# A change to a kernel

A Trainium2 kernel in raw Bass. Each change is traced through the code before it is run; then its result is given, and at the end why.

## The inputs

From the reference program:

~~~python
kernel_name = 'mk_gnn_ffn_d2_gnn_r8_33c9d3'
~~~

The reference program's inputs, by name, type and shape:

~~~text
x: float32 [6250, 256]
src: int32 [106250]
dst: int32 [106250]
L0_gnn_W1: float32 [256, 256]
L0_gnn_b1: float32 [256]
L0_gnn_W2: float32 [256, 256]
L0_gnn_b2: float32 [256]
L0_gnn_prelu_a: float32 []
L0_ffn_W_ih: float32 [1024, 256]
L0_ffn_W_hh: float32 [1024, 256]
L0_ffn_b_ih: float32 [1024]
L0_ffn_b_hh: float32 [1024]
L0_ffn_W_lin: float32 [2, 256]
L0_ffn_b_lin: float32 [2]
L0_ffn_fw_att: float32 [1, 256]
L0_ffn_bw_att: float32 [1, 256]
L1_gnn_W: float32 [8, 256, 32]
L1_gnn_a: float32 [8, 64]
L1_ffn_router_w1: float32 [256, 128]
L1_ffn_router_b1: float32 [128]
L1_ffn_router_w2: float32 [128, 6]
L1_ffn_router_b2: float32 [6]
L1_ffn_expert_w1: float32 [6, 256, 256]
L1_ffn_expert_b1: float32 [6, 256]
L1_ffn_expert_w2: float32 [6, 256, 256]
L1_ffn_expert_b2: float32 [6, 256]
L1_ffn_expert_w3: float32 [6, 256, 256]
L1_ffn_expert_b3: float32 [6, 256]
~~~

## The kernel

This version passes the check below. Parts that the changes do not touch are left out, as marked.

~~~python
from contextlib import ExitStack
import concourse.bass as bass
from concourse import mybir
F32 = mybir.dt.float32
I32 = mybir.dt.int32
ALU = mybir.AluOpType
ACT = mybir.ActivationFunctionType
AX = mybir.AxisListType
P = 128
N = 6250
D = 256
NB = 49
NP_ = NB * P
# ... lines 14 to 16 left out
E = 106250
TIT = 16
JT = 8
NIT = 52
NT = NIT * TIT
NJ = NT // JT
EP = NT * P
H8 = 8
C = 125
L = 50
BIG = 1.0e30
# ... lines 28 to 43 left out
    def sb(self, name, shape, dt=F32):
        return self.ctx.enter_context(self.nc.sbuf_tensor(name, shape, dt))
    def ps(self, name, shape, dt=F32):
        return self.ctx.enter_context(self.nc.psum_tensor(name, shape, dt))
    def sem(self, name):
        Mem.semaphores.append(self.nc.alloc_semaphore(name=name))
        return Mem.semaphores[-1]
# ... lines 51 to 56 left out
def stage_constants(nc, cst, io):
    with ExitStack() as ctx:
# ... lines 59 to 74 left out
        def _(sp):
            sp.dma_start(dst_i[:], io["dstT"]).then_inc(loaded, 16)
            for name, view in cst["loads"]:
                sp.dma_start(cst[name][:], view).then_inc(loaded, 16)
            sp.wait_ge(loaded, 16 * (1 + len(cst["loads"])))
        @block.gpsimd
        def _(pool):
            pool.iota(ii[:], [[1, P]], base=0, channel_multiplier=0).then_inc(iota_ok, 1)
            pool.iota(own_i[:], [[1, 1]], base=0, channel_multiplier=1).then_inc(iota_ok, 1)
            pool.memset(cst["ident"][:], 0.0).then_inc(zeroed, 1)
# ... lines 85 to 92 left out
        def _(dve):
            dve.memset(cst["ones"][:], 1.0).then_inc(v, 1)
            dve.memset(cst["rel"][:, :, NT:NT + 2], 0.0).then_inc(v, 1)
            dve.wait_ge(iota_ok, 2)
            dve.tensor_copy(cst["iota"][:], ii[:]).then_inc(v, 1)
            dve.wait_ge(loaded, 16 * (1 + len(cst["loads"])))
            dve.tensor_copy(cst["first"][:, 0, :], dst_i[0:1, :]).then_inc(v, 1)
            dve.tensor_copy(cst["first"][:, 1, 0:NJ], dst_i[0:1, :].rearrange("p (g k) -> p g k", k=JT)[:, :, 0:1]
                            .rearrange("p g k -> p (g k)")).then_inc(v, 1)
# ... lines 102 to 106 left out
            dve.tensor_tensor(cst["rel"][:, 1, 0:NT].rearrange("p (g k) -> p g k", k=JT),
                              dst_f[:].rearrange("p (g k) -> p g k", k=JT),
                              ps[:, 2, 0:NJ].unsqueeze(2).to_broadcast([P, NJ, JT]), ALU.subtract).then_inc(v, 1)
# ... lines 110 to 119 left out
            dve.tensor_scalar(many[:], many[:], float(NP_), None, ALU.mult).then_inc(run_v, 1)
# ... lines 121 to 145 left out
            dve.tensor_copy(cst["window"][:], fixed[:]).then_inc(v, 1)
        @block.tensor
        def _(pe):
# ... lines 149 to 152 left out
            pe.matmul(ps[:, 2, 0:NJ], cst["ones"][0:1, :], heads, start=True, stop=True).then_inc(bc, 1)
def narrow_or_wide(cst, eng, program):
    for flag, joint in ((0, JT), (1, 1)):
        other_case = eng.value_load(cst["wide"][0:1, flag:flag + 1], min_val=0, max_val=1)
        with eng.If(other_case < 1):
# ... lines 158 to 164 stand in the diff
    ROUNDS = NT // RT
    turns = kind != "edge"
    firsts_of = {"edge": 0, "mid": 2, "last": 2}[kind]
    with ExitStack() as ctx:
        m = Mem(nc, ctx)
        rows = m.sb(f"{name}_rows", [P, RT, W])
        onehot = m.sb(f"{name}_onehot", [P, OG, JT, P])
        sel = m.sb(f"{name}_sel", [P, OG, P])
        raw = [m.sb(f"{name}_raw{b}", [P, W]) for b in range(4)]
        x = [m.sb(f"{name}_x{b}", [P, D]) for b in range(2)]
        low, inv = m.sb(f"{name}_low", [P, D]), m.sb(f"{name}_inv", [P, 1])
        window = [m.sb(f"{name}_window{b}", [P, 3, P]) for b in range(2)]
        part = [m.ps(f"{name}_part{b}", [P, 512]) for b in range(4)]
        fixed = m.ps(f"{name}_fixed", [P, 512])
        iota = fixed[:, 0:P]
        if bias is not None:
            bias_row, bias = bias, fixed[:, P:P + D]
        if turns:
            psT = [m.ps(f"{name}_psT{b}", [P, 512]) for b in range(2)]
        if kind == "mid":
# ... lines 185 to 191 stand in the diff
            at_node = [m.sb(f"{name}_at_node{b}", [P, 2, D]) for b in range(2)]
            row = [m.sb(f"{name}_row{b}", [P, D]) for b in range(2)]
            st, mv = m.sb(f"{name}_st", [P, 6]), m.sb(f"{name}_mv", [P, 2])
            var, std, rstd = (m.sb(f"{name}_{n}", [P, 1]) for n in ("var", "std", "rstd"))
        rows_in = [m.sem(f"{name}_rows_in{i}") for i in range(RT // G4)]
        summed, group_done, raw_ready = m.sem(f"{name}_summed"), m.sem(f"{name}_group_done"), m.sem(f"{name}_raw_ready")
        held = m.sem(f"{name}_held")
        onehot_ready, cleared = m.sem(f"{name}_onehot_ready"), m.sem(f"{name}_cleared")
        v, inverting, scaled = m.sem(f"{name}_v"), m.sem(f"{name}_inverting"), m.sem(f"{name}_scaled")
        ready, stored = m.sem(f"{name}_ready"), m.sem(f"{name}_stored")
# ... lines 202 to 204 left out
        std_in, std_ready, x1_ready = m.sem(f"{name}_std_in"), m.sem(f"{name}_std_ready"), m.sem(f"{name}_x1_ready")
        issue = m.sem(f"{name}_issue")
        alone_ready, alone_added, copied = (m.sem(f"{name}_{n}") for n in ("alone_ready", "alone_added", "copied"))
        deg_in, deg_turned, deg_v = m.sem(f"{name}_deg_in"), m.sem(f"{name}_deg_turned"), m.sem(f"{name}_deg_v")
        filled, fill_stored = m.sem(f"{name}_filled"), m.sem(f"{name}_fill_stored")
# ... lines 210 to 215 stand in the diff
        @block.sync
        def _(sp):
            sp.sem_inc(stored, 2 * per_store)
            if kind == "last":
                first = windows(mybir.EngineType.SP, 0, 2)
# ... lines 221 to 230 stand in the diff
                        sp.wait_ge(made_out, g + 3)
                    if kind == "last":
                        sp.wait_ge(x1_ready, g + 1)
                    sp.wait_ge(stored, per_store * g + 2 * per_store)
# ... lines 235 to 255 stand in the diff
        @block.scalar
        def _(act):
            act.sem_inc(raw_ready, 4)
            act.sem_inc(turned_out, 2)
# ... lines 260 to 269 stand in the diff
                    act.wait_ge(made, k + 1)
                if kind == "last":
                    act.wait_ge(turned_out, k + 2)
                act.sem_inc(issue, 1)
                put = turned_x[b][:] if kind == "mid" else acc[:, 0:2, bass.ds(at, P)]
                act.activation(put, psT[b][:, 0:D].rearrange("p (k n) -> p k n", k=2), ACT.Copy).then_inc(turned_out, 1)
            def copy_made(k, b):
                act.wait_ge(made, k + 3)
# ... lines 278 to 287 stand in the diff
                    if turns and not (opening and u < 2):
                        copy_turned(g - 2, u % 2, first and first[u - 2 if opening else u])
                    if kind == "mid" and not (opening and u < 3):
                        copy_made(g - 3, (u + 1) % 2)
                    act.wait_ge(group_done, g + 1)
                    act.wait_ge(scaled, g + 1)
# ... lines 294 to 314 stand in the diff
            dve.tensor_copy(iota, cst["iota"][:]).then_inc(held, 1)
            if bias is not None:
                dve.tensor_copy(bias, bias_row[:]).then_inc(held, 1)
            dve.wait_ge(held, 1 if bias is None else 2)
# ... lines 319 to 326 left out
                dve.tensor_tensor_scan(upto[:], cst["ones"][:, 0:NB], total[:], 0.0, ALU.mult, ALU.add
                                       ).then_inc(deg_v, 1)
# ... lines 329 to 334 left out
            def finish(g, u):
                b = u % 2
                at = [0]
                def link(ins):
                    at[0] += 1
                    ins.then_inc(v, 1)
                    dve.wait_ge(v, NV * g + at[0])
# ... lines 342 to 359 stand in the diff
                    dve.wait_ge(node_in[b], 16 * g + 32 - 16 * b)
                    link(dve.tensor_tensor(x[b][:], x[b][:], at_node[b][:, 1, :], ALU.add))
                link(dve.tensor_scalar(low[:], x[b][:], 0.0, cst["slope"][:, 0:1], ALU.min, ALU.mult))
                bent = dve.scalar_tensor_tensor(out=x[b][:], in0=x[b][:], scalar=0.0, in1=low[:], op0=ALU.max,
                                                op1=ALU.add)
                if kind == "mid":
# ... lines 366 to 385 left out
            def one_group(g, u):
# ... lines 387 to 389 left out
                dve.tensor_copy(sel[:, u % OG, 0:1], cst["shared"][:, bass.ds(g, 1)]).then_inc(onehot_ready, 1)
            def groups_of_tiles():
                dve.memset(rows[:, :, D:D + 1], 1.0).then_inc(cleared, 1)
# ... lines 393 to 398 left out
                def round_of(i, last):
                    for u in range(RG):
                        g = RG * i + u
                        if not last or u + LA < RG:
                            dve.wait_ge(raw_ready, g + LA + 1)
                            one_group(g + LA, u + LA)
                        finish(g, u)
# ... lines 406 to 408 left out
            def tiles_alone():
# ... lines 410 to 412 left out
                with dve.Fori(0, NT // 4) as i:
                    first = nc.values_load_multi_w_load_instructions(
                        cst["first"][0:1, 0, bass.ds(4 * i, 4)], engines=[mybir.EngineType.DVE], min_val=0,
                        max_val=NP_ - 1)[1]
                    for u in range(4):
# ... lines 418 to 421 left out
                        dve.wait_ge(summed, RT + 1 + t)
# ... lines 423 to 425 left out
                dve.wait_ge(alone_added, NT + 4)
                with dve.Fori(0, NJ // 4) as i:
                    first = windows(mybir.EngineType.DVE, 4 * i, 4)
                    for u in range(4):
                        g = 4 * i + u
                        dve.wait_ge(raw_ready, g + 3)
                        if kind == "last":
                            dve.wait_ge(turned_out, g + 1)
                        dve.tensor_copy(window[u % 2][:], acc[:, :, bass.ds(first[u], P)]).then_inc(copied, 1)
# ... lines 435 to 440 left out
        def _(pe):
            pe.sem_inc(summed, RT)
            pe.sem_inc(turned, 2)
            pe.sem_inc(made, 2)
            def count_starts():
                pe.wait_ge(deg_in, 16)
                pe.transpose(psT[0][:, 0:NB], by_block[:], cst["ident"][0:NB, 0:NB]).then_inc(deg_turned, 1)
# ... lines 448 to 451 left out
            def turn(g, b):
# ... lines 453 to 455 left out
                for k in range(2):
                    ins = pe.transpose(psT[b][:, k * P:(k + 1) * P], frm[:, k * P:(k + 1) * P], cst["ident"][:])
                ins.then_inc(turned, 1)
            def make(g, b):
                pe.wait_ge(turned_out, g + 3)
                pe.wait_ge(made_out, g + 2)
# ... lines 462 to 467 stand in the diff
                if turns and not (opening and u < 2) and not (isinstance(g, int) and g == NJ + 2):
                    turn(g - 2, u % 2)
            def groups_of_tiles():
                pe.wait_ge(cleared, 2)
                if kind == "mid":
                    count_starts()
                pe.wait_ge(rows_in[0], 16 * G4)
                pe.wait_ge(onehot_ready, 2)
                pe.matmul(part[0][:, 0:D + 1], sel[:, 0, :], rows[:, 0, 0:D + 1], start=True, stop=False)
                def round_of(i, opening=False, ending=False):
                    for u in range(RG):
# ... lines 479 to 490 stand in the diff
                        ins.then_inc(group_done, 1)
                        if not (ending and u == RG - 1):
                            pe.wait_ge(onehot_ready, 2 * g + 4)
                            pe.wait_ge(raw_ready, g + 2)
                            pe.matmul(part[(u + 1) % 4][:, 0:D + 1], sel[:, (u + 1) % OG, :], rows[:, t, 0:D + 1],
                                      start=True, stop=False).then_inc(summed, 1)
# ... lines 497 to 499 left out
                round_of(ROUNDS - 1, ending=True)
                for g in range(NJ, NJ + 3):
                    make_and_turn(g, g % RG)
            def tiles_alone():
                if kind == "mid":
                    count_starts()
# ... lines 506 to 512 stand in the diff
                            lhs = rows[:, t, k * P:(k + 1) * P] if k < 2 else cst["ones"][:]
                            ins = pe.matmul(part[t % 4][:, k * P:(k + 1) * P], lhs, onehot[:, t % 4, 0, :], start=True,
                                            stop=True)
                        ins.then_inc(summed, 1)
                def round_of(i, opening):
                    for u in range(RG):
                        g = RG * i + u
                        make_and_turn(g, u, opening)
                        pe.wait_ge(copied, g + 1)
# ... lines 522 to 529 stand in the diff
                    round_of(i, False)
                for g in range(NJ, NJ + 3):
                    make_and_turn(g, g % RG)
            for flag, program in ((0, groups_of_tiles), (1, tiles_alone)):
                other_case = pe.value_load(cst["wide"][0:1, flag:flag + 1], min_val=0, max_val=1)
# ... lines 535 to 543 left out
def stage_nodes(nc, cst, name, make, steps, loads=(), norm=True, keep=None, keep_row=False, hT=None, hT_add=None, proj=None,
                outs=(), rows_too=None, starts=None):
    turns = proj is not None
    with ExitStack() as ctx:
# ... lines 548 to 575 left out
        stored = [m.sem(f"{name}_stored{u}") for u in range(2)]
# ... lines 577 to 582 left out
        def load(eng, g, u):
            for i, src in enumerate(loads):
                eng.dma_start(bufs[u][i][:], batch(src, g)).then_inc(loaded[u], 16)
        @block.sync
        def _(sp):
            for u in range(2):
                sp.sem_inc(kept[u], 16)
                sp.sem_inc(rows_kept[u], 16)
                sp.sem_inc(stored[u], 16)
            if starts is not None:
                load(sp, 0, 0)
            def body(g, u, n):
# ... lines 595 to 599 left out
                if proj is not None:
                    sp.wait_ge(prod_out, BG * g + BG + 1)
                    for dram, a, b in outs:
                        sp.dma_start(batch(dram, g), y[u][:, :, a:b]).then_inc(stored[u], 16)
# ... lines 604 to 612 left out
            for u, count in ((0, NG - NG // 2), (1, NG // 2)):
# ... lines 614 to 617 left out
                if proj is not None:
                    sp.wait_ge(stored[u], 16 * no * count + 16)
# ... lines 620 to 638 left out
        def _(dve):
            dve.sem_inc(v, V0)
            def body(g, u, n):
                at = [0]
                def link(ins):
                    at[0] += 1
                    ins.then_inc(v, 1)
                    dve.wait_ge(v, V0 + nv * g + at[0])
                if loads:
                    dve.wait_ge(loaded[u], 16 * len(loads) * n + 16 * len(loads))
# ... lines 649 to 674 left out
        def _(act):
            act.sem_inc(turn_out, 1)
            act.sem_inc(prod_out, 1)
            def fix(g, u):
                act.wait_ge(hturned, g + 1)
                for k in range(2):
                    ins = act.activation(hfix[u][:, k, :], hT[:, k, bass.ds(g * BC, BC)], ACT.Identity,
                                         bias=hT_add[:, k:k + 1])
# ... lines 683 to 685 left out
            def body(g, u, n):
# ... lines 687 to 691 left out
                for b in range(BG + 1 if turns else 0):
# ... lines 693 to 698 left out
                    if b > 0 and proj is not None:
                        act.wait_ge(prod, BG * g + b + 1)
                        if b == 1:
                            act.wait_ge(stored[u], 16 * no * n + 16)
# ... lines 703 to 746 left out
def stage_load(nc, name, pairs):
    with ExitStack() as ctx:
# ... lines 749 to 751 left out
        def _(sp):
            for to, view in pairs:
                sp.dma_start(to if isinstance(to, bass.AP) else to[:], view).then_inc(done, 16)
# ... lines 755 to 761 left out
def stage_lstm_inputs(nc, cst, io, xT, mem):
    with ExitStack() as ctx:
        m = Mem(nc, ctx)
        bih, bhh = m.sb("bih", [P, 8]), m.sb("bhh", [P, 8])
        w_in, placed, summed = m.sem("xp_w_in"), m.sem("xp_placed"), m.sem("xp_summed")
# ... lines 767 to 769 left out
        def _(sp):
            sp.dma_start(bih[:], io["b_ih"]).then_inc(w_in, 16)
            sp.dma_start(bhh[:], io["b_hh"]).then_inc(w_in, 16)
            sp.dma_start(mem["wih"][:], rows2(io["WihT"])).then_inc(w_in, 16)
            sp.dma_start(mem["whh"][:], rows2(io["WhhT"])).then_inc(w_in, 16)
            sp.wait_ge(w_in, 64)
        @block.vector
        def _(dve):
            dve.memset(mem["nxt"][:], 0.0).then_inc(summed, 1)
            dve.tensor_copy(mem["xs"][:, 0], by_chunk[:, 0]).then_inc(placed, 1)
            dve.wait_ge(w_in, 64)
            dve.tensor_tensor(mem["gate_bias"][:], bih[:], bhh[:], ALU.add).then_inc(summed, 1)
            dve.wait_ge(placed, 2)
            dve.wait_ge(summed, 2)
        @block.scalar
        def _(act):
            act.activation(mem["xs"][:, 1], by_chunk[:, 1], ACT.Copy).then_inc(placed, 1)
            act.wait_ge(placed, 2)
def stage_sweeps(nc, cst, mem, name, sweeps, skip=0, unless=None, blanks=None):
# ... lines 789 to 791 left out
    with ExitStack() as ctx:
# ... lines 793 to 825 left out
        def _(pe):
# ... lines 827 to 834 left out
            def program():
                with pe.Fori(0, sweeps) as w:
                    with pe.Fori(0, LS // 2) as r:
                        for u in range(2):
                            from_inputs(2 * (r + R0) + u, u)
                            pe.wait_ge(h_ready[0], w * (LS + 1) + 2 * r + u + 1)
                            for half in range(2):
                                for q, gate in enumerate(GATES):
                                    col = gate * D + half * P
                                    pe.matmul(ps[u][half][:, q * C:(q + 1) * C], whh[:, 0, col:col + P], h[:, 0, :],
                                              start=False, stop=False, skip_group_check=True)
                            pe.wait_ge(h_ready[1], w * (LS + 1) + 2 * r + u + 1)
                            for half in range(2):
                                for q, gate in enumerate(GATES):
                                    col = gate * D + half * P
                                    ins = pe.matmul(ps[u][half][:, q * C:(q + 1) * C], whh[:, 1, col:col + P],
                                                    h[:, 1, :], start=False, stop=(q == 3), skip_group_check=True)
                                ins.then_inc(gates[half], 1)
                pe.wait_ge(judged, 2)
                pe.transpose(ps_far[0:1, :], far[:, 0:1], cst["ident"][:]).then_inc(far_turned, 1)
            only_if_needed(pe, program)
        @block.scalar
        def _(act):
            def program():
                with act.Fori(0, sweeps) as w:
                    with act.Fori(0, LS // 2) as r:
                        for u in range(2):
                            s = w * LS + 2 * r + u
                            for k in range(2):
                                act.wait_ge(gates[k], s + 1)
                                for q in (0, 1, 3, 2):
                                    to = qc[:, k, 0:C] if q == 3 else gs[:, k, q * C:(q + 1) * C]
                                    act.activation(to, ps[u][k][:, q * C:(q + 1) * C],
                                                   ACT.Tanh if q == 3 else ACT.Sigmoid,
                                                   bias=gate_bias[:, 4 * k + q:4 * k + q + 1]).then_inc(acted[k], 1)
                            for k in range(2):
                                act.wait_ge(c_ready[k], s + 1)
                                act.activation(tc[k][:], qc[:, k, C:2 * C], ACT.Tanh).then_inc(tc_ready[k], 1)
            only_if_needed(act, program)
        @block.gpsimd
        def _(pool):
            def program():
                hs = hist[:, :, 0:N].rearrange("p k (c s) -> p k s c", s=L)
                for k in range(2):
                    pool.sem_inc(noted[k], 1)
                with pool.Fori(0, sweeps) as w:
                    with pool.Fori(0, LS) as s:
                        for k in range(2):
                            pool.wait_ge(h_ready[k], w * (LS + 1) + s + 2)
                            pool.tensor_copy(hs[:, k, bass.ds(s + skip, 1), :].rearrange("p a c -> p (a c)"), h[:, k, :]
                                             ).then_inc(noted[k], 1)
            only_if_needed(pool, program)
        @block.vector
        def _(dve):
            def program():
                with dve.Fori(0, sweeps) as w:
                    dve.tensor_copy(start[:], nxt[:]).then_inc(loaded, 1)
                    dve.tensor_copy(qc[:, :, C:2 * C], nxt[:, 2:4, :]).then_inc(loaded, 1)
                    for k in range(2):
                        dve.wait_ge(noted[k], w * LS + 1)
                        dve.tensor_copy(h[:, k, :], nxt[:, k, :]).then_inc(h_ready[k], 1)
                    with dve.Fori(0, LS // 2) as r:
                        for u in range(2):
                            s = w * LS + 2 * r + u
                            for k in range(2):
                                dve.wait_ge(acted[k], 4 * s + 3)
                                dve.tensor_tensor(pr[k][:], gs[:, k, 0:2 * C], qc[:, k, :], ALU.mult
                                                  ).then_inc(mixed[k], 1)
                                dve.wait_ge(mixed[k], s + 1)
                                dve.tensor_tensor(qc[:, k, C:2 * C], pr[k][:, 0:C], pr[k][:, C:2 * C], ALU.add
                                                  ).then_inc(c_ready[k], 1)
                            for k in range(2):
                                dve.wait_ge(acted[k], 4 * s + 4)
                                dve.wait_ge(tc_ready[k], s + 1)
                                dve.wait_ge(noted[k], s + 1)
                                dve.tensor_tensor(h[:, k, :], gs[:, k, 2 * C:3 * C], tc[k][:], ALU.mult
                                                  ).then_inc(h_ready[k], 1)
                    for k in range(2):
                        dve.wait_ge(h_ready[k], w * (LS + 1) + LS + 1)
                        dve.wait_ge(c_ready[k], w * LS + LS)
                    for k in range(2):
                        dve.tensor_copy(nxt[:, k, 1:C], h[:, k, 0:C - 1]).then_inc(shifted, 1)
                        dve.tensor_copy(nxt[:, 2 + k, 1:C], qc[:, k, C:2 * C - 1]).then_inc(shifted, 1)
                    dve.wait_ge(shifted, 4 * w + 4)
                dve.tensor_tensor(dif[:], nxt[:], start[:], ALU.subtract).then_inc(loaded, 1)
                dve.wait_ge(loaded, 2 * sweeps + 1)
                dve.tensor_tensor(dif[:], dif[:], dif[:], ALU.mult).then_inc(judged, 1)
                dve.wait_ge(judged, 1)
                dve.tensor_reduce(far[:, 0:1], dif[:].rearrange("p k c -> p (k c)"), AX.X, ALU.max).then_inc(judged, 1)
                dve.wait_ge(far_turned, 1)
                dve.tensor_reduce(far[0:1, 1:2], ps_far[0:1, :], AX.X, ALU.max).then_inc(judged, 1)
                dve.wait_ge(judged, 3)
                dve.tensor_scalar(mem["settled"][:], far[0:1, 1:2], SETTLED * SETTLED, None, ALU.is_le
                                  ).then_inc(judged, 1)
            only_if_needed(dve, program)
def stage_gated_sums(nc, cst, io, hist, tail, proj):
    TC = 500
    NC_ = 13
    with ExitStack() as ctx:
# ... lines 934 to 937 left out
        wt, at = m.sb("hs_wt", [D // H8, H8, D]), m.sb("hs_at", [D // H8, 2, H8])
# ... lines 939 to 946 left out
        summed, less_ready, h2_ready = m.sem("gs_summed"), m.sem("gs_less_ready"), m.sem("gs_h2_ready")
# ... lines 948 to 952 left out
        def _(sp):
            for to, frm in ((wl, io["W_lin"]), (bl, io["b_lin"].to_broadcast([P, 2])), (fw, io["fw"]), (bw, io["bw"])):
                sp.dma_start(to[:], frm).then_inc(w_in, 16)
            sp.dma_start(wt[:], io["headWT"]).then_inc(heads_in, 16)
            sp.dma_start(at[:], io["headA"]).then_inc(heads_in, 16)
            sp.dma_start(proj[:, :, 0:D], rows2(io["headW"])).then_inc(heads_in, 16)
# ... lines 959 to 980 left out
        def _(act):
# ... lines 982 to 990 left out
            for i in range(NC_):
# ... lines 992 to 997 left out
                for k in range(2):
                    ins = act.activation(less[i % 2][:, k, 0:n], gate[i % 2][:, 0:n], ACT.Identity,
                                         scale=nfw[:, k:k + 1], bias=two[:, 0:1])
                ins.then_inc(less_ready, 1)
            act.wait_ge(heads_made, 1)
            act.activation(proj[:, :, D:D + 2 * H8], ps_head[:], ACT.Copy).then_inc(ended, 1)
# ... lines 1004 to 1073 left out
def stage_attention(nc, cst, io, table, x2, to, acc):
    G4, RB, RO, GI = 4, 4, 16, TIT // JT
    AHEAD = RB * TIT
    W = D + H8
    GE = JT * P
    with ExitStack() as ctx:
        m = Mem(nc, ctx)
        rows = m.sb("at_rows", [P, RB * TIT, W])
# ... lines 1082 to 1096 left out
        last = m.sb("at_last", [1, H8, 1])
# ... lines 1098 to 1101 left out
        onehot = m.sb("at_onehot", [P, RO, P])
        cuts = onehot[0:NJ].rearrange("g (k c) e -> g k (c e)", c=2)
        sel = m.sb("at_sel", [P, 4, P])
        raw = [m.sb(f"at_raw{b}", [P, W]) for b in range(2)]
        faded_raw = m.sb("at_faded_raw", [P, W])
        inv = m.sb("at_inv", [P, H8])
        x = [m.sb(f"at_x{b}", [P, D]) for b in range(2)]
        x2_row = [m.sb(f"at_x2_row{b}", [P, D]) for b in range(2)]
        part = [m.ps(f"at_part{i}", [P, 512]) for i in range(4)]
# ... lines 1111 to 1120 left out
        rows_in = [m.sem(f"at_rows_in{i}") for i in range(RB)]
# ... lines 1122 to 1127 left out
        summed, group_done, copied = m.sem("at_summed"), m.sem("at_group_done"), m.sem("at_copied")
        cleared, finishing = m.sem("at_cleared"), m.sem("at_finishing")
        x2_in = [m.sem(f"at_x2_in{b}") for b in range(2)]
        x_ready, stored = m.sem("at_x_ready"), m.sem("at_stored")
        forth_done, faded, added = m.sem("at_forth_done"), m.sem("at_faded"), m.sem("at_added")
        spread_out, scaled = m.sem("at_spread_out"), m.sem("at_scaled")
        block_turned = m.sem("at_block_turned")
        issue = m.sem("at_issue")
        block = ctx.enter_context(nc.Block())
        NV, ENDS, CARRIES, TURNS = 21, (2, 12), (9, 16), 6
        NF, FILL_ENDS, FILL_CARRY = 3, 12, 15
        def tiles_in_groups(eng, program, alone_rounds=0):
# ... lines 1140 to 1146 left out
        def windows(at, n):
            return nc.values_load_multi_w_load_instructions(cst["window"][0:1, bass.ds(at, n)],
                                                            engines=[mybir.EngineType.SP], min_val=0, max_val=NP_)[1]
        @block.sync
        def _(sp):
# ... lines 1152 to 1179 left out
            def program(n, u, left):
                if left == 3:
                    load(n + 3, (u + 1) % 2)
                first = windows(GI * n, 2 * GI if left else GI)
                for k in range(GI):
                    g = GI * n + k
                    sp.wait_ge(x_ready, g + 1)
                    sp.wait_ge(stored, 16 * g + 32)
                    sp.dma_start(to[bass.ds(first[k], P), :], x[k][:]).then_inc(stored, 16)
                    if left:
                        sp.dma_start(x2_row[k][:], x2[bass.ds(first[GI + k], P), :]).then_inc(x2_in[k], 16)
            tiles_in_groups(sp, program)
            sp.wait_ge(stored, 16 * NJ + 32)
            def ending(joint):
# ... lines 1194 to 1218 left out
        def _(act):
# ... lines 1220 to 1246 left out
            def program(joint):
                def copy_out(n, u, k):
                    g = GI * n + k
                    act.wait_ge(group_done, g + 1)
                    act.wait_ge(scaled, 3 * g + 3)
                    act.sem_inc(issue, 1)
                    act.activation(raw[k][:], part[(GI * u + k) % 4][:, 0:W], ACT.Copy).then_inc(copied, 1)
                def group(n, u, left):
                    for t in range(TIT):
                        if left:
                            prepare(n + 1, (u + 1) % RB, TIT + t)
                        if left >= 2:
                            prepare(n + 2, (u + 2) % RB, t)
                        if joint > 1 and t % JT == JT - 1:
                            copy_out(n, u, t // JT)
                tiles_in_groups(act, group)
            narrow_or_wide(cst, act, program)
        @block.vector
        def _(dve):
# ... lines 1266 to 1270 left out
                def link(ins):
                    mark(ins)
                    dve.wait_ge(f, at[0])
# ... lines 1274 to 1327 left out
                def link(ins):
                    mark(ins)
                    dve.wait_ge(v, NV * n + at[0] + 2)
# ... lines 1331 to 1387 left out
            def program(joint):
                alone = joint == 1
# ... lines 1390 to 1456 left out
                def group(n, u, left):
                    for t in range(TIT):
# ... lines 1459 to 1465 left out
                        if alone:
                            if t % 4 == 0:
                                first = nc.values_load_multi_w_load_instructions(
                                    cst["first"][0:1, 0, bass.ds(TIT * n + t, 4)], engines=[mybir.EngineType.DVE],
                                    min_val=0, max_val=NP_ - 1)[1]
# ... lines 1471 to 1497 left out
        def _(pe):
# ... lines 1499 to 1548 left out
            def program(joint):
                alone = joint == 1
# ... lines 1551 to 1603 left out
def stage_route(nc, cst, io, x3, xs_d, plan, weights):
    NF = 4
    with ExitStack() as ctx:
# ... lines 1607 to 1639 left out
        def _(sp):
            for to, frm in ((rw1, rows2(io["rw1"])), (rb1, io["rb1"]), (rw2, io["rw2"]), (rb2, io["rb2"].to_broadcast([P, NEXP]))):
                sp.dma_start(to[:], frm).then_inc(w_in, 16)
            for g in range(NG):
# ... lines 1644 to 1648 left out
                sp.dma_start(f[g % NF][0][:, :, 0:D], blocks_of(x3[0:NP_, :])[g]).then_inc(f_in[g % NF], 16)
# ... lines 1650 to 1662 left out
        def _(act):
# ... lines 1664 to 1686 left out
            def double(g):
                act.wait_ge(f_ready, g + 1)
                act.activation(f[g % NF][1][:, :, 0:D], f[g % NF][0][:, :, 0:D], ACT.Copy).then_inc(doubled, 1)
# ... lines 1690 to 1705 left out
        def _(pe):
# ... lines 1707 to 1735 left out
            def rank(g):
# ... lines 1737 to 1741 left out
                pe.matmul(psc[:, 1, :], cst["ones"][:], flat, start=True, stop=True).then_inc(ranked, 1)
# ... lines 1743 to 1753 left out
        def _(dve):
# ... lines 1755 to 1758 left out
            def measure(g):
                rows = f[g % NF][0]
# ... lines 1761 to 1771 left out
            def scale(g):
                rows = f[g % NF][0]
# ... lines 1774 to 1791 left out
                def link(ins):
                    mark(ins)
                    dve.wait_ge(v, NV * g + at[0] + 1)
# ... lines 1795 to 1861 left out
            step(dve.tensor_tensor_scan(upto[:], cst["ones"][0:1, 0:NEXP], nt[:], 0.0, ALU.mult, ALU.add))
# ... lines 1863 to 1888 left out
def stage_experts(nc, cst, xs_d, plan, allw, out):
    with ExitStack() as ctx:
# ... lines 1891 to 1895 left out
        ids = [m.sb(f"ex_ids{u}", [P, 2], I32) for u in range(2)]
# ... lines 1897 to 1906 left out
        added, issue = [m.sem(f"ex_added{u}") for u in range(2)], m.sem("ex_issue")
        block = ctx.enter_context(nc.Block())
        def load_plan(name, eng_type, at, n, top):
            return nc.values_load_multi_w_load_instructions(plan[name][0:1, bass.ds(at, n)], engines=[eng_type],
                                                            min_val=0, max_val=top)[1]
        @block.sync
        def _(sp):
# ... lines 1914 to 1919 left out
            with sp.Fori(0, STEPS // NX) as i:
                first = load_plan("row", mybir.EngineType.SP, NX * i + NX, NX, NEXP * REG)
                for u in range(NX):
                    sp.wait_ge(gated, NX * i + u + 1)
                    sp.sem_inc(issue, 1)
                    sp.wait_ge(turned, NX * i + u + 1)
                    sp.sem_inc(issue, 1)
# ... lines 1927 to 1932 left out
        def _(pool):
            def add(s, u, even=None, odd=None):
                pool.wait_ge(y_ready, s + 3)
                pool.sem_inc(issue, 1)
                if even is not None:
                    pool.wait_ge(added[0], even)
                    pool.sem_inc(issue, 1)
                    pool.wait_ge(added[1], odd)
                    pool.sem_inc(issue, 1)
# ... lines 1942 to 1954 left out
        def _(act):
# ... lines 1956 to 1958 left out
            def take(s, u):
                act.wait_ge(turned, s + 1)
                act.wait_ge(l1, s + 1)
                act.sem_inc(issue, 1)
                act.activation(xT[u][:], psT[u][:], ACT.Copy).then_inc(xT_ready, 1)
            def bend(s, u, ps, to, made, ready, used, col):
                act.wait_ge(used, s + 1)
                act.wait_ge(made, s + 3)
                act.sem_inc(issue, 1)
                for half in range(2):
                    act.activation(to[u][:, half, :], ps[u][:, half, :], ACT.Relu,
                                   bias=cur[u][:, col + half:col + half + 1]).then_inc(ready, 1)
# ... lines 1971 to 1979 left out
        def _(dve):
# ... lines 1981 to 1996 left out
            def steps_of(i):
                e = load_plan("expert", mybir.EngineType.DVE, NX * i + 1, NX + 1, NEXP - 1)
                for q in range(NX):
# ... lines 2000 to 2003 left out
                    if not (isinstance(i, int) and i == 0 and q < 2):
                        dve.wait_ge(added[u], 32 * (NX // 2 * i + q // 2))
                        dve.sem_inc(issue, 1)
# ... lines 2007 to 2062 left out
def build(nc, io, out):
    def dram(name, shape, dt=F32):
        return nc.dram_tensor(name, shape, dt, kind="Internal").ap()
    Mem.semaphores = []
    with ExitStack() as ctx:
        m = Mem(nc, ctx)
        cst = {
            "ident": m.sb("ident", [P, P]), "before": m.sb("before", [P, P]), "iota": m.sb("iota", [P, P]), "ones": m.sb("ones", [P, P]),
            "rel": m.sb("rel", [P, 2, NT + 2]), "first": m.sb("first", [1, 2, NT], I32),
            "wide": m.sb("wide", [1, 2], I32),
            "sel": m.sb("sel", [P, NJ]), "shared": m.sb("shared", [P, NJ]), "window": m.sb("window", [1, NJ], I32), "ids": m.sb("ids", [P, NT], I32),
            "own_p": m.sb("own_p", [P, 1]), "by_tile": m.sb("by_tile", [1, REG // T2]),
# ... lines 2075 to 2081 stand in the diff
        x2_d, xs_d = dram("x2_d", (NP_ + P, D)), dram("xs_d", (XR, RW))
        deg_d = dram("deg_d", (NP_ + P, 1))
        with ExitStack() as lctx:
            acc = Mem(nc, lctx).sb("acc", [P, 3, NP_ + P])
            hist = acc[:, 0:2, 0:NP_]
# ... lines 2087 to 2140 left out
def layout(z):
    import numpy as np
    a = {k: np.asarray(v) for k, v in z.items()}
    src = np.concatenate([a["src"], np.zeros(EP - E, np.int32)]).reshape(NT, P)
# ... lines 2145 to 2148 left out
    half_cols = lambda v: np.ascontiguousarray(v.reshape(-1, P).T)
    flat = dst.reshape(-1)
    ringed = np.concatenate([[-1], flat, [-1]]).astype(np.int32)
    groups = np.stack([ringed[j * JT * P:(j + 1) * JT * P + 2] for j in range(NJ)])
    halves = lambda w: np.ascontiguousarray(w.reshape(NEXP, 2, P, D).transpose(2, 0, 1, 3))
    cols2 = lambda b: np.ascontiguousarray(b.reshape(NEXP, 2, P).transpose(2, 0, 1))
# ... lines 2155 to 2160 stand in the diff
        "WihT": np.ascontiguousarray(a["L0_ffn_W_ih"].T), "WhhT": np.ascontiguousarray(a["L0_ffn_W_hh"].T),
        "b_ih": gate_cols(a["L0_ffn_b_ih"]), "b_hh": gate_cols(a["L0_ffn_b_hh"]),
        "W_lin": np.ascontiguousarray(a["L0_ffn_W_lin"].reshape(2, 2, P).transpose(2, 1, 0)),
        "b_lin": row(a["L0_ffn_b_lin"]), "fw": half_cols(a["L0_ffn_fw_att"]), "bw": half_cols(a["L0_ffn_bw_att"]),
        "dst_groups": groups, "headW": np.ascontiguousarray(a["L1_gnn_W"].transpose(1, 0, 2).reshape(D, D)),
# ... lines 2166 to 2174 left out
def kernel(**inputs):
# ... lines 2176 to 2180 left out
    io = {k: nc.dram_tensor(f"in_{k}", a.shape, mybir.dt.from_np(a.dtype), kind="ExternalInput").ap()
# ... lines 2182 to 2186 left out
~~~

## The check

Each version is built for the chip and then run in the instruction-level simulator with its race detector on. The run must end, and the outputs must be finite and agree with the reference within bounds. A version can fail by a data race, a semaphore race, a deadlock, NaN or inf, wrong values, a read of memory that it has not written, or a refusal by the build. The simulator fills memory that was never written with NaN and refuses most reads of bytes that still belong to an earlier tile.

## Change 1, to the kernel above

~~~diff
--- before.py
+++ after.py
@@ -158,7 +158,7 @@
             program(joint)
 def stage_row_pass(nc, cst, name, kind, table, to, degrees=None, w=None, bias=None, own=None, acc=None):
     G4 = 8
-    RT = 2 * TIT
+    RT = 4 * TIT
     RG = RT // JT
     OG, LA = 4, 3
     W = D + 4
@@ -185,7 +185,7 @@
             turned_x = [m.sb(f"{name}_xT{b}", [P, 2, P]) for b in range(2)]
             psY = m.ps(f"{name}_psY", [P, 512])
             y = [m.sb(f"{name}_y{b}", [P, D]) for b in range(2)]
-            fill = m.sb(f"{name}_fill", [P, NT * H8])
+            fill = m.sb(f"{name}_fill", [P, NT // 2])
             by_block = m.sb(f"{name}_by_block", [NB, P])
             deg, total, upto, none = (m.sb(f"{name}_{n}", [P, NB]) for n in ("deg", "total", "upto", "none"))
         if kind == "last":
@@ -210,6 +210,25 @@
         block = ctx.enter_context(nc.Block())
         per_store = 32 if degrees is not None and kind == "edge" else 16
         NV = {"edge": 2, "mid": 4, "last": 10}[kind]
+        row_in = [m.sem(f"{name}_row_in{q}") for q in range(2)]
+        BY_SP, SP_ROWS, ACT_ROWS = 84, 12, 8
+        SP_LAG = 3 if kind == "mid" else 1
+        def load_rows(eng, eng_type, q, i, at, n):
+            src = nc.values_load_multi_w_load_instructions(cst["row_ids"][0:1, bass.ds(P * i + at, n)],
+                                                           engines=[eng_type], min_val=0, max_val=NP_ - 1)[1]
+            for k in range(n):
+                eng.dma_start(rows[at + k:at + k + 1, RT - 1, 0:D], table[bass.ds(src[k], 1), :]
+                              ).then_inc(row_in[q], 16)
+        def sp_rows(sp, i, c):
+            if SP_ROWS * c < BY_SP:
+                if c == 0 and not (isinstance(i, int) and i == 0):
+                    sp.wait_ge(group_done, RG * i)
+                    sp.sem_inc(issue, 1)
+                load_rows(sp, mybir.EngineType.SP, 0, i, SP_ROWS * c, SP_ROWS)
+        def act_rows(act, i, c):
+            at = BY_SP + ACT_ROWS * c
+            if at < P:
+                load_rows(act, mybir.EngineType.Activation, 1, i, at, min(ACT_ROWS, P - at))
         def windows(eng_type, at, n):
             return nc.values_load_multi_w_load_instructions(cst["window"][0:1, bass.ds(at, n)], engines=[eng_type],
                                                             min_val=0, max_val=NP_)[1]
@@ -221,10 +240,13 @@
                 for b in range(2):
                     for c in range(2):
                         sp.dma_start(at_node[b][:, c, :], own[c][bass.ds(first[b], P), :]).then_inc(node_in[b], 16)
-            def round_of(i, last):
+            def round_of(i, last, alone):
                 first = windows(mybir.EngineType.SP, RG * i, RG if last else RG + firsts_of)
                 for u in range(RG):
                     g, b = RG * i + u, u % 2
+                    ahead = (u + SP_LAG) // RG
+                    if not alone and not (last and ahead):
+                        sp_rows(sp, i + ahead, (u + SP_LAG) % RG)
                     if kind == "edge":
                         sp.wait_ge(scaled, g + 5)
                     if kind == "mid":
@@ -235,21 +257,37 @@
                     frm = y[b] if kind == "mid" else x[b]
                     sp.dma_start(to[bass.ds(first[u], P), :], frm[:]).then_inc(stored, 16)
                     if per_store == 32:
-                        sp.dma_start(degrees[bass.ds(first[u], P), :], raw[u][:, D:D + 1]).then_inc(stored, 16)
+                        sp.dma_start(degrees[bass.ds(first[u], P), :], raw[u % 4][:, D:D + 1]).then_inc(stored, 16)
                     if kind == "last" and not (last and u >= RG - 2):
                         for c in range(2):
                             sp.dma_start(at_node[b][:, c, :], own[c][bass.ds(first[u + 2], P), :]
                                          ).then_inc(node_in[b], 16)
-            with sp.Fori(0, ROUNDS - 1) as i:
-                round_of(i, False)
-            round_of(ROUNDS - 1, True)
-            sp.wait_ge(stored, per_store * (NJ + 2))
+            def program(joint):
+                alone = joint == 1
+                if alone:
+                    with sp.Fori(0, ROUNDS) as i:
+                        sp.wait_ge(summed, RT * i + RT)
+                        for c in range(RG):
+                            sp_rows_alone(i, c)
+                else:
+                    for c in range(SP_LAG):
+                        sp_rows(sp, 0, c)
+                with sp.Fori(0, ROUNDS - 1) as i:
+                    round_of(i, False, alone)
+                round_of(ROUNDS - 1, True, alone)
+                sp.wait_ge(stored, per_store * (NJ + 2))
+            def sp_rows_alone(i, c):
+                if SP_ROWS * c < BY_SP:
+                    load_rows(sp, mybir.EngineType.SP, 0, i, SP_ROWS * c, SP_ROWS)
+            narrow_or_wide(cst, sp, program)
         @block.gpsimd
         def _(pool):
             for t in range(NT):
                 if t % G4 == 0:
                     pool.wait_ge(summed, t + G4)
                     pool.sem_inc(issue, 1)
+                if t % RT == RT - 1:
+                    continue
                 pool.indirect_dma_start(rows[:, t % RT, 0:D], None, table[0:NP_, :],
                                         bass.IndirectOffsetOnAxis(cst["ids"][:, t:t + 1], 0)
                                         ).then_inc(rows_in[t % RT // G4], 16)
@@ -260,10 +298,12 @@
             act.sem_inc(made_out, 2)
             if kind == "mid":
                 act.dma_start(by_block[:], degrees[0:NP_, :].rearrange("(b p) o -> b (p o)", p=P)).then_inc(deg_in, 16)
-                act.activation(fill[:], cst["ones"][:, 0:1].to_broadcast([P, NT * H8]), ACT.Copy, scale=-BIG
+                act.activation(fill[:], cst["ones"][:, 0:1].to_broadcast([P, NT // 2]), ACT.Copy, scale=-BIG
                                ).then_inc(filled, 1)
                 act.wait_ge(filled, 1)
-                act.dma_start(cst["runs"].rearrange("(p t) h -> p (t h)", p=P), fill[:]).then_inc(fill_stored, 16)
+                for q in range(2 * H8):
+                    act.dma_start(cst["runs"].rearrange("(p t) h -> p (t h)", p=P)[:, q * NT // 2:(q + 1) * NT // 2], fill[:]
+                                  ).then_inc(fill_stored, 16)
             def copy_turned(k, b, at):
                 act.wait_ge(turned, k + 3)
                 if kind == "mid":
@@ -278,10 +318,10 @@
                 act.wait_ge(stored, 16 * k + 16)
                 act.sem_inc(issue, 1)
                 act.activation(y[b][:], psY[:, 0:D], ACT.Copy).then_inc(made_out, 1)
-            def round_of(i, opening):
+            def round_of(i, opening, alone, ending=False):
                 first = None
                 if kind == "last":
-                    first = windows(mybir.EngineType.Activation, 0, 2) if opening else \
+                    first = windows(mybir.EngineType.Activation, 0, RG - 2) if opening else \
                         windows(mybir.EngineType.Activation, RG * i - 2, RG)
                 for u in range(RG):
                     g = RG * i + u
@@ -294,21 +334,37 @@
                     if per_store == 32:
                         act.wait_ge(stored, per_store * g + per_store)
                     act.sem_inc(issue, 1)
-                    act.activation(raw[u][:, 0:D + 1], part[u][:, 0:D + 1], ACT.Copy).then_inc(raw_ready, 1)
+                    act.activation(raw[u % 4][:, 0:D + 1], part[u % 4][:, 0:D + 1], ACT.Copy).then_inc(raw_ready, 1)
                     if kind == "last":
                         act.wait_ge(std_in, g + 1)
                         act.activation(std[:], var[:], ACT.Sqrt).then_inc(std_ready, 1)
-            round_of(0, True)
-            with act.Fori(1, ROUNDS) as i:
-                round_of(i, False)
-            first = windows(mybir.EngineType.Activation, NJ - 2, 2) if kind == "last" else None
-            for g in range(NJ, NJ + 3):
-                if turns and g < NJ + 2:
-                    copy_turned(g - 2, g % 2, first and first[g - NJ])
-                if kind == "mid":
-                    copy_made(g - 3, (g + 1) % 2)
+                    ahead = (u + 1) // RG
+                    if not alone and not (ending and ahead):
+                        act_rows(act, i + ahead, (u + 1) % RG)
+            def program(joint):
+                alone = joint == 1
+                if alone:
+                    with act.Fori(0, ROUNDS) as i:
+                        act.wait_ge(summed, RT * i + RT)
+                        for c in range(RG):
+                            act_rows(act, i, c)
+                else:
+                    act_rows(act, 0, 0)
+                round_of(0, True, alone)
+                with act.Fori(1, ROUNDS - 1) as i:
+                    round_of(i, False, alone)
+                round_of(ROUNDS - 1, False, alone, True)
+                finish_rounds()
+            def finish_rounds():
+                first = windows(mybir.EngineType.Activation, NJ - 2, 2) if kind == "last" else None
+                for g in range(NJ, NJ + 3):
+                    if turns and g < NJ + 2:
+                        copy_turned(g - 2, g % 2, first and first[g - NJ])
+                    if kind == "mid":
+                        copy_made(g - 3, (g + 1) % 2)
+            narrow_or_wide(cst, act, program)
             if kind == "mid":
-                act.wait_ge(fill_stored, 16)
+                act.wait_ge(fill_stored, 32 * H8)
         @block.vector
         def _(dve):
             dve.sem_inc(scaled, 4)
@@ -342,18 +398,18 @@
                 dve.wait_ge(raw_ready, g + 5)
                 if kind == "edge":
                     dve.wait_ge(scaled, g + 4)
-                link(dve.tensor_scalar(inv[:], raw[u][:, D:D + 1], 1.0, None, ALU.max))
+                link(dve.tensor_scalar(inv[:], raw[u % 4][:, D:D + 1], 1.0, None, ALU.max))
                 dve.sem_inc(inverting, 1)
                 link(dve.reciprocal(inv[:], inv[:]))
                 if kind == "edge":
                     dve.wait_ge(stored, per_store * g + per_store)
-                    dve.tensor_scalar(x[b][:], raw[u][:, 0:D], inv[:, 0:1], None, ALU.mult).then_inc(scaled, 1)
+                    dve.tensor_scalar(x[b][:], raw[u % 4][:, 0:D], inv[:, 0:1], None, ALU.mult).then_inc(scaled, 1)
                     return
                 if kind == "mid":
                     dve.wait_ge(turned, g + 1)
                 if kind == "last":
                     dve.wait_ge(stored, 16 * g + 16)
-                link(dve.scalar_tensor_tensor(out=x[b][:], in0=raw[u][:, 0:D], scalar=inv[:, 0:1], in1=bias,
+                link(dve.scalar_tensor_tensor(out=x[b][:], in0=raw[u % 4][:, 0:D], scalar=inv[:, 0:1], in1=bias,
                                               op0=ALU.mult, op1=ALU.add))
                 dve.sem_inc(scaled, 1)
                 if kind == "last":
@@ -462,6 +518,9 @@
                 for k in range(2):
                     ins = pe.matmul(psY[:, 0:D], turned_x[b][:, k, :], w[:, k, :], start=(k == 0), stop=(k == 1))
                 ins.then_inc(made, 1)
+            def rows_loaded(i):
+                for q, n in enumerate((BY_SP, P - BY_SP)):
+                    pe.wait_ge(row_in[q], 16 * n * i + 16 * n)
             def make_and_turn(g, u, opening=False):
                 if kind == "mid" and not (opening and u < 3):
                     make(g - 3, (u + 1) % 2)
@@ -479,12 +538,15 @@
                         g = RG * i + u
                         for t in range(JT * u, JT * u + JT):
                             if t % G4 == 0:
-                                pe.wait_ge(rows_in[t // G4], 16 * G4 * i + 16 * G4)
+                                by_pool = G4 - 1 if t + G4 == RT else G4
+                                pe.wait_ge(rows_in[t // G4], 16 * by_pool * i + 16 * by_pool)
                             if t == JT * u:
                                 pe.wait_ge(onehot_ready, 2 * g + 2)
+                            if t == RT - 1:
+                                rows_loaded(i)
                             if t == JT * u + JT // 2:
                                 make_and_turn(g, u, opening)
-                            ins = pe.matmul(part[u][:, 0:D + 1], onehot[:, u, t % JT, :], rows[:, t, 0:D + 1],
+                            ins = pe.matmul(part[u % 4][:, 0:D + 1], onehot[:, u % OG, t % JT, :], rows[:, t, 0:D + 1],
                                             start=False, stop=(t == JT * u + JT - 1))
                             if t < JT * u + JT - 1:
                                 ins.then_inc(summed, 1)
@@ -506,7 +568,10 @@
                 with pe.Fori(0, ROUNDS) as i:
                     for t in range(RT):
                         if t % G4 == 0:
-                            pe.wait_ge(rows_in[t // G4], 16 * G4 * i + 16 * G4)
+                            by_pool = G4 - 1 if t + G4 == RT else G4
+                            pe.wait_ge(rows_in[t // G4], 16 * by_pool * i + 16 * by_pool)
+                        if t == RT - 1:
+                            rows_loaded(i)
                         pe.wait_ge(alone_ready, RT * i + t + 1)
                         pe.wait_ge(alone_added, RT * i + t + 1)
                         for k in range(3):
@@ -522,8 +587,8 @@
                         pe.wait_ge(raw_ready, g + 1)
                         pe.wait_ge(alone_added, NT + 4)
                         for k in range(2):
-                            pe.transpose(part[u][:, k * P:(k + 1) * P], window[u % 2][:, k, :], cst["ident"][:])
-                        pe.matmul(part[u][:, D:D + 1], window[u % 2][:, 2, :], cst["ident"][:, 0:1], start=True,
+                            pe.transpose(part[u % 4][:, k * P:(k + 1) * P], window[u % 2][:, k, :], cst["ident"][:])
+                        pe.matmul(part[u % 4][:, D:D + 1], window[u % 2][:, 2, :], cst["ident"][:, 0:1], start=True,
                                   stop=True).then_inc(group_done, 1)
                 round_of(0, True)
                 with pe.Fori(1, ROUNDS) as i:
@@ -2075,7 +2140,8 @@
             "slope": m.sb("slope", [P, 1]), "start": m.sb("run_start", [P, NB], I32), "runs": dram("runs", (EP, H8)),
             "own_edges": dram("own_edges", (NT, H8, P)), "cut_lines": dram("cut_lines", (NT, 2 * P + 2)),
         }
-        cst["loads"] = [("slope", io["prelu_a"].to_broadcast([P, 1])), ("ids", io["srcT"])]
+        cst["row_ids"] = m.sb("row_ids", [1, NT // (4 * TIT) * P], I32)
+        cst["loads"] = [("row_ids", io["src_rows"]), ("slope", io["prelu_a"].to_broadcast([P, 1])), ("ids", io["srcT"])]
         stage_constants(nc, cst, io)
         tables = [dram(f"table{i}", (NP_ + P, D)) for i in range(2)]
         xn_d, x1_d = (dram(n, (NP_ + P, D)) for n in ("xn_d", "x1_d"))
@@ -2155,6 +2221,7 @@
     return {
         "x": np.concatenate([a["x"], np.zeros((NP_ + P - N, D), np.float32)]),
         "idx": tiles(src), "srcT": np.ascontiguousarray(src.T),
+        "src_rows": np.ascontiguousarray(src[4 * TIT - 1::4 * TIT]).reshape(1, -1),
         "dstT": np.ascontiguousarray(dst.T),
         "prelu_a": a["L0_gnn_prelu_a"].reshape(1, 1),
         "W1T": np.ascontiguousarray(a["L0_gnn_W1"].T), "W2T": np.ascontiguousarray(a["L0_gnn_W2"].T),
~~~

### Trace

1. Hunks in order.
 - RT goes 32 to 64, so RG = 8 and ROUNDS = 832/64 = 13; `rows` becomes [128, 64, 260] fp32 and `rows_in` goes from 4 to 8 semaphores.
 - `fill` shrinks to [P, 416].
 - New `row_in[0..1]`, `load_rows`, `sp_rows`, `act_rows`: tile RT-1 = 63 is loaded row by row, partitions 0..83 by SP and 84..127 by ACT.
 - SP `round_of` gains `alone` and a lag, `raw[u % 4]`, and a joint/alone program.
 - Pool skips every t with t % 64 == 63.
 - ACT: 16 fill stores, a wider opening window, `raw[u % 4]`, `part[u % 4]`, `act_rows` after each group, a wait of 32*H8.
 - DVE: `raw[u % 4]`.
 - PE: `rows_loaded`, `by_pool`, `part[u % 4]`, `onehot[:, u % OG, ...]`.
 - `cst["row_ids"]` [1, 1664] with its load, and `src_rows` in the layout.

2. Fill. Each partition of `runs` has 832*8 = 6656 elements. The 16 slices of 416 (q*832//2) cover exactly 6656. Completion is 16*16 = 256 = 32*H8. The source is written under `filled` before the stores. This closes.

3. Row ids. `src[63::64]` takes rows 63, 127, ..., 831: 13 rows of 128 = 1664 ids, equal to NT//64*128. The load is one more entry of `cst["loads"]`, and both waits are `16 * (1 + len(cst["loads"]))`. `load_rows` reads from P*i+at; the largest index is 128*12+127 = 1663. In bounds, and written in the constants stage.

4. Coverage. SP chunks c = 0..6 give 12*7 = 84 rows. ACT chunks c = 0..5 start at 84, 92, 100, 108, 116, 124, the last with 4 rows: 44 in all. `rows_loaded(i)` waits 16*84*(i+1) = 1344(i+1) and 704(i+1). Round 0 is 1344 and 704, round 6 is 9408 and 4928, round 12 is 17472 and 9152. The counts match. Column D of tile 63 comes from the memset under `cleared`. Pool puts 7 increments per round on `rows_in[7]`, and PE waits 16*7*(i+1): match.

5. Can round i+1's row increments satisfy PE's wait for round i? SP starts them after `sp.wait_ge(group_done, RG * i)` with the new i; ACT does so at u = 7 after `act.wait_ge(group_done, g + 1)`. Both values come after the tile-63 matmul of the older round, which follows its `rows_loaded`. The counts cannot mix.

6. Does SP's new wait block the pipeline? For "mid", SP_LAG = 3, so at u = 5 SP waits group_done 8i+8 with groups through 8i+4 stored.
 - PE in group 8i+7 runs make(8i+4), which waits made_out 8i+6. With the initial 2, that is copy_made through 8i+3.
 - copy_made(8i+3) waits stored 16*(8i+3)+16. With the initial 32, that is stores through 8i+1, already done.
 - The store of 8i+4 waits made_out 8i+7, done by ACT in its group 8i+7 before its own group_done wait.
 So group_done reaches 8i+8. For "edge", the wait falls at u = 7; ACT's copy of 8i+3, needed by the start matmul of 8i+7, needs stores only through 8i+1. The last chunks (c = 6 at u = 3 for "mid", u = 5 otherwise; ACT c = 5 at u = 4) are issued before PE needs tile 63 in group 7. No cycle in the printed lines.

7. Slot indices. g = 8i+u, so g % 4 = u % 4 and `part`, `raw`, `sel` keep their old rotation; x's parity b = u % 2 holds as well. ACT's opening window of 6 is indexed u-2 = 0..5; the last call reads windows(94, 8). Good. The DVE lines that fill `onehot` are left out.

8. Who still reads rows[:, 63] when it is overwritten? PE's loop ends a group with `ins.then_inc(group_done, 1)` at t = 63 for u = 7. Then, unless ending, PE issues
 `pe.matmul(part[(u + 1) % 4][:, 0:D + 1], sel[:, (u + 1) % OG, :], rows[:, t, 0:D + 1], start=True, stop=False).then_inc(summed, 1)`
 with t still 63. That is a second read of the tile, after the increment of group_done, and its own increment is on `summed`.

9. Does anything else order that read before the writes? Round 0 to 1:
 - SP waits group_done 8, increments `issue`, loads registers and writes rows[0:12, 63, 0:256]. Group_done 8 is posted by the previous matmul. Around this place SP's other waits concern `scaled`, `made_out`, `x1_ready` and `stored` of groups up to 7, which need group_done of at most 8. None needs the matmul that opens group 8.
 - ACT at u = 7 waits group_done 8 and scaled 8, copies raw[3], then issues rows[84:92, 63]. The opening matmul waits `raw_ready, g + 2` = 9, which with the initial 4 means five copies (groups 0..4), and `onehot_ready` 18. Neither delays ACT's DMA.
 - Pool's gate for its own tiles is `pool.wait_ge(summed, t + G4)`, which counts the carry matmul. The row-wise writes have no such wait in the joint program; the alone program does have `wait_ge(summed, RT * i + RT)`.
 The suspicion stands: write after read on rows[0:128, 63, 0:256], unordered. The Trainium skill's architecture page says that engines run in parallel and synchronise only through semaphores, and that unsynced access to the same memory is a real hazard.

10. Is the joint path the one that runs? If the alone path ran, the gates on `summed` would cover tile 63. The `wide` values are computed in omitted lines; sorted-destination groups with windows of P nodes are the case the joint program is built for, so it is the likely path.

11. Space in "mid", bytes per partition: rows 66560, acc 76800 if open in this stage, onehot 16384, sel 2048, raw 4160, x 2048, low 1024, window 3072, turned_x and y 4096, fill 1664, by_block 512, four small tensors 784: 179152. Printed constants add about 26.8 KB, giving about 206000 against about 212,800. Weights and other tensors are in omitted lines, so the full total cannot be formed. What is printed fits. The semaphore total is not visible either.

12. Ranking. Row ids, counts, chunking and waits for progress hold. The refill of tile 63 by SP and ACT is ordered only after group_done, while PE's carry matmul reads the same bytes after that increment. It recurs at every round boundary on the joint path, first in the edge pass, and does not depend on timing for a detector that follows semaphores. A space or semaphore refusal is only possible. The forecast is a data race.

Verdict before the run: it fails with a data race (chance of passing: 12 in 100).

### Result

The version failed with a data race.

~~~text
RaceCondition: Single-core race (core 0)
WRITE(s1_rows) without proper synchronization with prior op READ(s1_rows) which is PE instruction #272, but this WRITE is only synchronized with PE instructions through #271. The current op is SDMA packets on HWDGE queue of Activation (qActDynamicHW) engines 0 (#44 on engine 0).
Prior Instruction I-11754 :  PE Matmult wait:S[s1_raw_ready]>=9 out=[dt.float32@s1_part0_set:[[512, 128], [1, 257]]] in=[dt.float32@s1_rows_set+16380:[[16640, 128], [1, 257]], dt.float32@s1_sel_set:[[512, 128], [1, 128]]] start_tensor_calc=True stop_tensor_calc=False tile_size=(128, 128) tile_position=(0, 0)  update:S[s1_summed]++1
Current Instruction I-8703 : ACT DMACopy out=[dt.float32@s1_rows_set+1414140:[[16640, 1], [1, 256]], R64[Activation_bcreg0_lo:Activation_bcreg0_hi]] in=[dt.float32@table0_set:R[Activation_tmp_8701][[256, 1], [1, 256]], R64[Activation_bcreg0_lo:Activation_bcreg0_hi]] queue=qActDynamicHW mode=Copy oob_is_err=True cce_op=AluOpType.bypass single_packet=False ant_dge_precooked=True  update:S[s1_row_in1]+=16
~~~

## Trying a fix

Steps 8 and 9 found it: PE #272 is the carry matmul (`raw_ready` 9) reading tile 63. The detector credits only #271. Offset 1414140 = 84*16640 + 16380: ACT's first row. SP and ACT both need `summed` at `RT * i + RT`, the carry's count.

~~~diff
--- before.py
+++ after.py
@@ -223,5 +223,5 @@
             if SP_ROWS * c < BY_SP:
                 if c == 0 and not (isinstance(i, int) and i == 0):
-                    sp.wait_ge(group_done, RG * i)
+                    sp.wait_ge(summed, RT * i + RT)
                     sp.sem_inc(issue, 1)
                 load_rows(sp, mybir.EngineType.SP, 0, i, SP_ROWS * c, SP_ROWS)
@@ -229,4 +229,7 @@
             at = BY_SP + ACT_ROWS * c
             if at < P:
+                if c == 0 and not (isinstance(i, int) and i == 0):
+                    act.wait_ge(summed, RT * i + RT)
+                    act.sem_inc(issue, 1)
                 load_rows(act, mybir.EngineType.Activation, 1, i, at, min(ACT_ROWS, P - at))
         def windows(eng_type, at, n):
~~~

With 64 at the start and 8 per group, `summed` reaches 128 at the first boundary only with the carry. That carry waits for copies through group 8i+4, which ACT has issued, and for one-hots that DVE builds after `finish(8i+4)`, which needs neither blocked queue to go further. A deadlock is therefore unlikely. Left-out lines, or a later fault in "mid" or "last", remain the risk. Chance of passing: 77 in 100.

The patched version passed the check.

The run confirms that waiting on `summed` closes the race without a deadlock or wrong values in the simulator; the patched version was not run on a chip. The patch cures the fault: both writers now follow the carry read. The first row loads no longer overlap that matmul, and what SP and ACT issue after them waits with them. The forecast on `finish(8i+4)` rested partly on left-out lines. The SP and ACT hunks were not tested separately; the message names only ACT's write, and SP's part rests on the printed code.

## Why change 1 failed

The rule, which the trace takes from the Trainium skill's architecture page: engines run in parallel and synchronise only through semaphores. It follows that a refill must be ordered after the slot's last read. In the first passing kernel Pool filled a round's last slot, 31, behind `pool.wait_ge(summed, t + G4)`, which counts the carry matmul; the change moved that slot to other writers. A chip could carry new rows instead of old ones into the next group; not run.

The trace in hindsight. The forecast was right; steps 8 and 9 decided it. A detail in step 7 is false: "the last call reads windows(94, 8)". That is the last call inside a round; ACT's last call is `windows(mybir.EngineType.Activation, NJ - 2, 2)`, at 102. It changes nothing. Step 9 is too broad. In "mid", SP's store of group 5 waits `made_out` 8, which needs `make(5)`, and PE runs that in group 8, after the carry. Nor are all 128 rows unordered: ACT's second chunk follows its wait for `group_done` 9, which comes after the carry, so of ACT's rows only 84 to 91 race at the first boundary. Of SP's rows, 0 to 11 race in "mid" and 0 to 23 in "edge", where the third chunk follows the store of group 8. Step 10 guessed the joint path from omitted lines; the message's read of `s1_sel` confirms it. Step 6 did not trace the "last" pass, and step 11 could not total the space; the build reached simulation, and the patched version passed, which settles the progress and space doubts for the simulator.

To carry over. When a buffer slot gains a new writer, find the slot's last reader, including a carry read issued after the group's done increment, and check that a wait orders the writer after that read has completed: on a count that the reader itself posts, or on one that is posted only after it completes.
